# A change to a kernel

A Trainium2 kernel in raw Bass. Each change is traced through the code before it is run; then its result is given, and at the end why.

## The inputs

From the reference program:

~~~python
kernel_name = 'mk_flamingo_gated_d4_seqx_r8_7754f0'
~~~

The reference program's inputs, by name, type and shape:

~~~text
x: float32 [8, 56, 256]
ctx_2048: float32 [8, 1500, 256]
itok_BxS_0_1023: int32 [8, 56]
mask_BxS2_bk0: bool [8, 1500]
mask_BxSxS2_ff0: float32 [8, 56, 1500]
g_xattn: float32 [4]
g_ffn: float32 [4]
L0_xattn_norm_w: float32 [256]
L0_xattn_wq: float32 [256, 256]
L0_xattn_wk: float32 [256, 256]
L0_xattn_wv: float32 [256, 256]
L0_xattn_wo: float32 [256, 256]
L0_xattn_wg: float32 [256, 256]
L0_ffn_gate_w: float32 [16, 256]
L0_ffn_w1: float32 [16, 352, 256]
L0_ffn_w2: float32 [16, 256, 176]
L0_ffn_shared_w1: float32 [704, 256]
L0_ffn_shared_w2: float32 [256, 352]
L1_xattn_W_kvc: float32 [256, 64]
L1_xattn_W_dq: float32 [256, 96]
L1_xattn_W_uq: float32 [96, 2048]
L1_xattn_W_qr: float32 [96, 1024]
L1_xattn_W_uk: float32 [64, 2048]
L1_xattn_W_kr: float32 [64, 64]
L1_xattn_W_uv: float32 [64, 2048]
L1_xattn_W_o: float32 [2048, 256]
L1_ffn_w_router: float32 [256, 16]
L1_ffn_we1: float32 [16, 256, 128]
L1_ffn_we3: float32 [16, 256, 128]
L1_ffn_we2: float32 [16, 128, 256]
L1_ffn_ws1: float32 [256, 512]
L1_ffn_ws3: float32 [256, 512]
L1_ffn_ws2: float32 [512, 256]
L2_xattn_wq: float32 [256, 256]
L2_xattn_bq: float32 [256]
L2_xattn_wk: float32 [256, 256]
L2_xattn_bk: float32 [256]
L2_xattn_wv: float32 [256, 256]
L2_xattn_bv: float32 [256]
L2_xattn_wo: float32 [256, 256]
L2_xattn_bo: float32 [256]
L2_ffn_router_gate: float32 [8, 256]
L2_ffn_expert_gate_up: float32 [8, 256, 256]
L2_ffn_expert_down: float32 [8, 128, 256]
L3_xattn_W_fc: float32 [256, 256]
L3_xattn_b_fc: float32 [256]
L3_xattn_W_q: float32 [256, 256]
L3_xattn_b_q: float32 [256]
L3_xattn_W_k: float32 [256, 256]
L3_xattn_b_k: float32 [256]
L3_xattn_W_v: float32 [256, 256, 1, 1]
L3_xattn_b_v: float32 [256]
L3_ffn_router_w: float32 [256, 8]
L3_ffn_gate_up_w: float32 [8, 256, 256]
L3_ffn_down_w: float32 [8, 128, 256]
L3_ffn_shared_gate_w: float32 [256, 128]
L3_ffn_shared_up_w: float32 [256, 128]
L3_ffn_shared_down_w: float32 [128, 256]
~~~

## The kernel

This version passes the check below. Parts that the changes do not touch are left out, as marked.

~~~python
import numpy as np
from contextlib import ExitStack
import concourse.bass as bass
from concourse import mybir
NSUB = 8
NB, NQ, QP = 8, 56, 64
TT, D, KT = 4, 256, 2
NTOK = NB * QP
PR = 2 * NQ
NCTX, CH, NCH = 1500, 500, 3
CT, NCT = 125, 12
NH, NP, HD = 16, 8, 16
NEG = -1.0e30
MOE = [dict(I=96, U=36, E=16, K=6, per=2), dict(I=128, U=20, E=16, K=4, per=1),
       dict(I=128, U=8, E=8, K=2, per=1), dict(I=128, U=9, E=8, K=2, per=1)]
MOE_BASE = [0, 36, 56, 64]
LOOK, NW = 8, 9
GT, NG = 8, 7
GW = GT * NW
WB = NQ * NW
GR, NGT = 126, 4
R, QC, HDL = 64, 96, 128
SCALE1 = float(1.0 / np.sqrt(192.0).astype(np.float32))
def flamingo_kernel(nc, A, out):
# ... lines 25 to 28 left out
    with ctx:
        def sb(name, shape, dt=F32):
            return ctx.enter_context(nc.sbuf_tensor(name, shape, dt))
        sems = {}
        def sem(name):
            if name not in sems:
                sems[name] = ctx.enter_context(nc.semaphore(name))
            return sems[name]
# ... lines 37 to 42 left out
        qT = sb("qT", [128, KT, NTOK])
# ... lines 44 to 47 left out
        headmask = sb("headmask", [128, 2, NP])
# ... lines 49 to 72 left out
        Qb = same_place.enter_context(nc.sbuf_tensor("Qb", [128, 2, KT, 8 * QP], F32R))
# ... lines 74 to 77 left out
        same_place.enter_context(nc.sbuf_tensor("below_queries", [128, 6 * KT * NCTX], F32))
        wus_b = same_place.enter_context(nc.sbuf_tensor("wus_b", [128, 2, 2, KT, 2 * 128], F32R))
        same_place.close()
        win = sb("win", [128, 3 * 2 * KT * NCTX + 2 * KT * 8 * QP])
        same_place.enter_context(nc.sbuf_tensor("below_mixture", [128, KT * NCTX], F32))
        mix = lambda name, shape, dt: same_place.enter_context(nc.sbuf_tensor(name, shape, dt))
        hs = mix("hs", [128, 2, KT, NB * NQ], F32R)
# ... lines 85 to 87 left out
        sg = mix("sg", [128, 2, NB * NQ], F32)
        pb = mix("pb", [128, 2, NB * NQ], F32)
# ... lines 90 to 96 left out
        qlo = oT
# ... lines 98 to 105 left out
        segf = sb("segf", [128, NB * NQ])
        seg = qT[:, 0, 0:NB * NQ].bitcast(I32)
# ... lines 108 to 111 left out
        anyv = sb("anyv", [128, 2, 2, NQ])
# ... lines 113 to 141 left out
        PT1 = qT[0:GW, :, :].rearrange("p k n -> p (k n)")[:, 0:896].rearrange("p (g c) -> p g c", g=NG)
# ... lines 143 to 152 left out
        def real(y):
            return y.rearrange("p (b q) -> p b q", q=QP)[:, :, 0:NQ]
        ATT = {0: 0, 2: 1, 3: 2}
        NPROJ = {0: 12, 2: 12, 3: 18}
        PB = (0, 1, 2, 7)
# ... lines 158 to 161 left out
        def _(pool):
            def split_weights(m, src):
                split_count[0] += 1
                pool.wait_ge(sem("ws_lead"), split_count[0])
                nc.gpsimd.tensor_tensor(ws[:, m, 1, :, :], src, ws[:, m, 0, :, :].bitcast(F32), ALU.subtract
                                        ).then_inc(sem("ws_split"), 1)
            split_count = [0]
            def context_rest(l, b, pieces=range(4)):
                for j in pieces:
                    pool.wait_ge(sem("ctx_hi"), b * 4 + (32 * ATT[l] + j + 1))
                    pool.sem_inc(sem("waits_met"), 1)
# ... lines 173 to 178 stand in the diff
                    pool.sem_inc(sem("waits_met"), 1)
                    o, c = g // NCH, g % NCH
                    nc.gpsimd.tensor_tensor(SUP[:, 1, o, CH * c:CH * c + CH], sup_f[:, g % 2, :],
                                            SUP[:, 0, o, CH * c:CH * c + CH].bitcast(F32), ALU.subtract).then_inc(sem("sup_lo"), 1)
            def up_rest(l, q, u):
                I, base = MOE[l]["I"], MOE_BASE[l]
                pool.wait_ge(sem("up_lead"), u + (base + 1))
                pool.sem_inc(sem("waits_met"), 1)
                nc.gpsimd.tensor_tensor(wus[q][:, 1, :, 0:2 * I], wu[:, q, :, 0:2 * I], wus[q][:, 0, :, 0:2 * I].bitcast(F32),
                                        ALU.subtract).then_inc(sem("up_split"), 1)
            def down_rest(l, q, u):
                I, base = MOE[l]["I"], MOE_BASE[l]
                pool.wait_ge(sem("down_lead"), u + (base + 1))
                pool.sem_inc(sem("waits_met"), 1)
# ... lines 193 to 208 left out
                        split_weights((2, 0, 1)[u], w3[:, (0, 2, 3)[u]])
                if U > 12:
                    with pool.Fori(1, U // 4 - 1) as i:
                        for q in range(4):
                            up_rest(l, (q + 2) % 4, i * 4 + (q + 2))
                            down_rest(l, q, i * 4 + q)
                for u in range(U // 4 * 4 - 4, U):
                    one_unit(l, u)
                    if l in (1, 2) and NSUB > 2 * l + 2:
                        context_rest(l + 1, 0, (u % 4,))
# ... lines 219 to 226 stand in the diff
            pool.wait_ge(sem("rows_ready"), 1)
            pool.wait_ge(sem("w1_in"), 16 * 15)
            pool.wait_ge(sem("sub_done"), 2)
            def masks(b, bi):
                by9 = lambda y: y.rearrange("p (t j) -> p t j", j=NW)
                by72 = lambda y: y.rearrange("p (g n) -> p g n", g=NG)
                G_ = nc.gpsimd
                def step(k, ins):
                    ins.then_inc(sem("mask1_step"), 1)
                    pool.wait_ge(sem("mask1_step"), b * 7 + k)
                    pool.sem_inc(sem("waits_met"), 1)
                pool.wait_ge(sem("s1_sb"), b + 1)
                pool.sem_inc(sem("waits_met"), 1)
                step(1, G_.tensor_tensor(by9(kid), segf[:, bass.ds(b * NQ, NQ)].rearrange("p (t o) -> p t o", o=1).broadcast_to([128, NQ, NW]),
                                         jrow.rearrange("p (o j) -> p o j", o=1).broadcast_to([128, NQ, NW]), ALU.subtract))
                step(2, G_.tensor_scalar(valid, kid, -0.5, None, ALU.is_gt))
                step(3, G_.tensor_scalar(kid, kid, NCTX - 0.5, None, ALU.is_lt))
                step(4, G_.tensor_tensor(anyv[:, bi, 0, :], by9(valid)[:, :, 0], by9(kid)[:, :, NW - 1], ALU.mult))
                step(5, G_.tensor_tensor(valid, kid, valid, ALU.mult))
                step(6, G_.tensor_scalar(madd[bi], valid, -NEG, NEG, ALU.mult, ALU.add))
                step(7, G_.tensor_tensor(by72(madd[bi]), by72(madd[bi]), blk.rearrange("p (o n) -> p o n", o=1).broadcast_to([128, NG, GW]),
                                         ALU.add))
                G_.tensor_scalar(anyv[:, bi, 1, :], anyv[:, bi, 0, :], -1.0, 1.0, ALU.mult, ALU.add).then_inc(sem("mask1_made"), 1)
            with pool.Fori(0, NB // 2) as i:
                for bi in range(2):
                    b = i * 2 + bi
                    pool.wait_ge(sem("g_turned"), b + 1)
                    nc.gpsimd.tensor_copy(grow4[:, bi, :], grow[:, bass.ds(i * 8 + 4 * bi, NGT)]).then_inc(sem("row_copied"), 1)
                    pool.wait_ge(sem("row_copied"), b + 1)
                    pool.sem_inc(sem("waits_met"), 1)
                    for t in range(NGT):
                        pool.indirect_dma_start(out=G[:, bi, t, :], out_offset=None, in_=A["ctxrows"],
                                                in_offset=bass.IndirectOffsetOnAxis(
                                                    ap=grow4[0:GR, bi, t:t + 1].bitcast(U32), axis=0)
                                                ).then_inc(sem(f"g_in{bi}"), 16)
                    masks(b, bi)
            if NSUB > 3:
                pool.wait_ge(sem("sub_done"), 3)
                pool.dma_start(w2, A["w2"]).then_inc(sem("w2_in"), 16)
# ... lines 266 to 281 stand in the diff
        @block.sync
        def _(sp):
            def load_context(l, b):
                a = ATT[l]
                sp.wait_ge(sem("ctx_lo"), b * 4 + (32 * a + 4))
                sp.sem_inc(sem("waits_met"), 1)
                if l == 0:
                    sp.wait_ge(sem("mean_done"), b * 2 + 2)
                    sp.sem_inc(sem("waits_met"), 1)
                sp.dma_start(ctxT, A["ctxT"][b]).then_inc(sem("ctx_in"), 16)
# ... lines 292 to 294 left out
            for b in range(NB):
                sp.dma_start(x[QP * (b % 2):QP * (b % 2) + NQ, b // 2, :], A["x"][b]).then_inc(sem("x_in"), 16)
            for dst, name in ((ident[:, :], "ident"), (turned_ident[:, :], "turned_ident"), (spread[:, :], "spread"), (headmask[:, :, :], "headmask"), (cols[:, :], "cols"),
# ... lines 298 to 307 left out
            def attention_loads(l):
                def load_mask(i, bi):
                    b = i * 2 + bi
                    if l == 0:
                        sp.wait_ge(sem("mask_used"), b + 1)
                        sp.sem_inc(sem("waits_met"), 1)
                        sp.dma_start(maskraw[:, bi, :], A["mask0"][b].partition_broadcast(128)).then_inc(sem(f"mask_in{bi}"), 16)
                    if l == 2:
                        sp.wait_ge(sem("mask_used"), b + (8 + 1))
                        sp.sem_inc(sem("waits_met"), 1)
                        for half in range(2):
                            sp.dma_start(maskf[NQ * half:NQ * half + NQ, bi, :], A["mask2"][b]).then_inc(sem(f"mask_in{bi}"), 16)
# ... lines 320 to 326 left out
            def mixture_loads(l):
                s = 2 * l + 1
                I, U, base = MOE[l]["I"], MOE[l]["U"], MOE_BASE[l]
                def unit(q, u):
                    sp.wait_ge(sem("down_split"), u + (base + 1))
                    sp.sem_inc(sem("waits_met"), 1)
                    sp.dma_start(wu[:, q, :, 0:2 * I], A[f"up{l}"][u]).then_inc(sem(f"w_in{q}"), 16)
                    sp.dma_start(wd[0:I, q, :], A[f"down{l}"][u]).then_inc(sem(f"w_in{q}"), 16)
                def probabilities(u):
                    sp.wait_ge(sem("pb_used"), u)
                    sp.dma_start(pb[:, u % 2, :].rearrange("p (b q) -> p b q", q=NQ),
                                 A["prT"][u - 1].rearrange("(b q) -> b q", q=QP)[:, 0:NQ].partition_broadcast(128)
# ... lines 339 to 342 left out
                if s + 1 < NSUB and l + 1 in ATT:
# ... lines 344 to 351 left out
                if l == 3:
                    sp.wait_ge(sem("prT_sb"), 1)
                    sp.dma_start(A["prT"], qT[0:8, 0, :]).then_inc(sem("prT_out"), 16)
# ... lines 355 to 363 left out
            for s in range(NSUB):
                l = s // 2
                if s % 2 == 0 and l in ATT:
                    attention_loads(l)
                elif s % 2:
                    mixture_loads(l)
            sp.wait_ge(sem("sub_done"), NSUB)
            for b in range(NB):
                sp.dma_start(out[b], x[QP * (b % 2):QP * (b % 2) + NQ, b // 2, :]).then_inc(sem("stored"), 16)
            sp.wait_ge(sem("stored"), 16 * NB)
        @block.tensor
        def _(pe):
            n_tr = [0]
            def tokens_to_T(src, s=None):
                for t in range(TT):
                    if s is not None:
                        pe.wait_ge(sem("h_ready"), TT * s + t + 1)
                    for k in range(KT):
                        last = nc.tensor.transpose(P[6 + k][:, 128 * t:128 * t + 128],
                                                   src[:, t, 128 * k:128 * k + 128], ident[:, :])
                last.then_inc(sem("tr_psum"), 1)
                n_tr[0] += 1
            def wait_T(n=None):
                n = n or n_tr[0]
                pe.wait_ge(sem("tr_act"), n)
                pe.wait_ge(sem("tr_dve"), n)
            def three_passes(out, w, x, k, first, last):
                for j, (wi, xi) in enumerate(((0, 0), (0, 1), (1, 0))):
                    ins = nc.tensor.matmul(out, w(wi, k), x(xi, k), start=first and j == 0, stop=last and j == 2)
                return ins
            def attention(l, part):
                a = ATT[l]
# ... lines 396 to 402 stand in the diff
                        pass
                    elif g - 4 < pa:
                        pe.wait_ge(sem("k_hi"), B * pa + (na + g - 3))
                        pe.wait_ge(sem("k_lo"), B * pa + (na + g - 3))
                    else:
                        pe.wait_ge(sem("v_ready"), B * 6 + (nv + g - 3 - pa))
                def features(B, g, m, src, before, banks):
                    for o in range(KT):
                        for c in range(NCH):
                            if banks is PB:
                                bank_free(B, g, before)
                            for k in range(KT):
                                last = three_passes(P[banks[g % len(banks)]][:, 0:CH],
                                                    lambda wi, k: ws[:, m, wi, k, 128 * o:128 * o + 128],
                                                    lambda xi, k: src[:, xi, k, CH * c:CH * c + CH], k, k == 0, k == 1)
                            last.then_inc(sem("proj_done"), 1)
                            g += 1
                def project_first(B, before, banks=PB):
                    pe.wait_ge(sem("ctx_lo"), B * 4 + (32 * a + 8))
                    features(B, 0, 2 if l == 3 else 0, C, before, banks)
# ... lines 423 to 431 stand in the diff
                            c0 = CT * (2 * j + jj)
                            for k in range(KT):
                                last = three_passes(P[PB[g % 4]][0:CT, D * jj:D * jj + D],
                                                    lambda xi, k: src[:, xi, k, c0:c0 + CT],
                                                    lambda wi, k: ws[:, 1, wi, k, :], k, k == 0, k == 1)
                        last.then_inc(sem("proj_done"), 1)
                def scores(n, B, p):
                    if p == 0:
                        pe.wait_ge(sem("k_hi"), B * pa + (na + pa))
                        pe.wait_ge(sem("k_lo"), B * pa + (na + pa))
                        pe.wait_ge(sem("k_turned"), B * 4 + (32 * a + 4))
                        pe.wait_ge(sem("qb_ready"), B * 6 + (48 * a + 6))
# ... lines 444 to 450 stand in the diff
                        nc.tensor.matmul(P[c][0:PR, 0:CH], Qb[:, 1, o, e:e + PR], K[:, 1, o, cs] if p % 4 < 2 else K2[:, o, cs],
                                         start=False, stop=True).then_inc(sem("s_done"), 1)
                def turn(n, p):
                    pe.wait_ge(sem("exp_done"), n + 1)
                    for g in range(NCH):
                        if g == 0:
                            pe.wait_ge(sem("pt_act"), n * 2 + 1)
                        elif g == 1:
                            pe.wait_ge(sem("pt_dve"), n + 1)
                        else:
                            pe.wait_ge(sem("pt_act"), n * 2 + 2)
# ... lines 462 to 466 left out
                def values(n, B, p):
                    if p == 0:
                        pe.wait_ge(sem("v_ready"), B * 6 + (nv + 6))
# ... lines 470 to 478 left out
                def heads_to_rows(B, bi):
                    pe.wait_ge(sem("oT_sb"), B + (8 * a + 1))
                    for k in range(KT):
                        for e, turn_to in enumerate((ident, turned_ident)):
# ... lines 483 to 487 left out
                def batch(B, bi, more):
                    n0 = B * 8 + 64 * a
                    for p in range(NP - 1):
                        scores(n0 + (p + 1), B, p + 1)
                        turn(n0 + p, p)
                        if p >= 1:
                            values(n0 + (p - 1), B, p - 1)
                    if more:
                        project_first(B + 1, n0 + 8)
                    turn(n0 + 7, 7)
                    values(n0 + 6, B, 6)
                    values(n0 + 7, B, 7)
# ... lines 500 to 507 stand in the diff
                    project_first(0, None, (0, 1, 2, 3, 4, 5))
                    return
                if part == "support keys":
                    support_keys(0, None)
# ... lines 512 to 519 stand in the diff
                batch(NB - 2, 0, True)
                batch(NB - 1, 1, False)
            def mixture(l):
                I, U, base, E = MOE[l]["I"], MOE[l]["U"], MOE_BASE[l], MOE[l]["E"]
                wait_T()
                for t in range(TT):
                    for k in range(KT):
                        last = nc.tensor.matmul(P[5][:, 16 * t:16 * t + E], hT[:, k, 128 * t:128 * t + 128],
                                                gw[:, l, k, 0:E], start=k == 0, stop=k == 1)
                last.then_inc(sem("logits"), 1)
# ... lines 530 to 535 left out
                def up(q, u):
# ... lines 537 to 539 left out
                    for half in range(2):
                        for kk in range(KT):
                            last = three_passes(P[k + 2 * half][0:I, 0:NB * NQ],
# ... lines 543 to 677 left out
            for s in range(NSUB):
                l = s // 2
                if s % 2 == 0 and l in ATT:
                    if l:
                        pe.wait_ge(sem("acc_done"), MOE_BASE[l] + 2)
                    attention(l, "first")
# ... lines 684 to 694 left out
                a = ATT[l]
                wait_T()
                src = hT
                if l == 3:
# ... lines 699 to 705 left out
                    src = oT
# ... lines 707 to 713 left out
                for o in range(KT):
                    for k in range(KT):
                        last = nc.tensor.matmul(P[QBANK[l][o]][:, :], wq[:, k, 128 * o:128 * o + 128], src[:, k, :],
# ... lines 717 to 742 left out
        def _(act):
# ... lines 744 to 748 left out
            def root(dst, src, n):
                act.wait_ge(sem("var_ready"), n)
                nc.scalar.activation(dst, src, ACT.Sqrt).then_inc(sem("std_ready"), 1)
# ... lines 752 to 755 left out
            def weights_lead(l):
# ... lines 757 to 760 left out
                for m, src in {0: ((0, w0[:, 1]), (1, w0[:, 2])), 2: ((0, w2[:, 0]), (1, w2[:, 1])),
                               3: ((2, w3[:, 0]), (0, w3[:, 2]), (1, w3[:, 3]))}[l]:
                    nc.scalar.activation(ws[:, m, 0, :, :], src, ACT.Copy).then_inc(sem("ws_lead"), 1)
            def first_context(l):
                act.wait_ge(sem("ctx_in"), 16 * (8 * ATT[l] + 1))
                for j in range(4):
                    context_lead(l, 0, j)
            def attention(l, part):
                a = ATT[l]
                na = (0, 48, 96)[a]
                pa = NPROJ[l] - 6
                pd = (0, 96, 192)[a]
                def leads(B, g, banks=PB):
                    for o in range(KT):
                        for c in range(NCH):
                            act.wait_ge(sem("proj_done"), B * NPROJ[l] + (pd + g + 1))
                            src = P[banks[g % len(banks)]][:, 0:CH]
                            if l == 3 and g < FIRST:
                                nc.scalar.activation(SUP[:, 0, o, CH * c:CH * c + CH], src, ACT.Relu,
                                                     bias=cols[:, 6 + o:7 + o]).then_inc(sem("k_hi"), 1)
                            elif l == 0:
                                nc.scalar.activation(K[:, 0, o, CH * c:CH * c + CH], src, ACT.Copy).then_inc(sem("k_hi"), 1)
                            else:
                                col = 4 + o if l == 2 else 10 + o
                                nc.scalar.activation(K[:, 0, o, CH * c:CH * c + CH], src, ACT.Identity, bias=cols[:, col:col + 1]
                                                     ).then_inc(sem("k_hi"), 1)
                            g += 1
                def keys_turned(B):
                    act.wait_ge(sem("k_hi"), B * pa + (na + pa))
# ... lines 790 to 802 left out
                def batch(i, bi, more):
                    B = i * 2 + bi
                    n0 = i * 16 + (64 * a + 8 * bi)
                    for p in range(NP - 1):
                        turned(n0 + p, p, (0,))
                        exps(n0 + (p + 1), bi, p + 1)
                        turned(n0 + p, p, (2,))
# ... lines 810 to 812 left out
                                act.wait_ge(sem("proj_done"), B * NPROJ[l] + (pd + NPROJ[l]))
# ... lines 814 to 816 left out
                    turned(n0 + 7, 7)
                    if more and l < 3:
                        keys_turned(B + 1)
                    act.wait_ge(sem("pv_done"), n0 + (8 + 2))
                    act.wait_ge(sem("o_taken"), B + (8 * a + 1))
                    src = P[5][:, :].rearrange("p (s n) -> p s n", s=4)[:, :, 0:PR].rearrange("p s (e q) -> p s e q", q=NQ)
                    dst = oTs[:, :, :].rearrange("p j (s n) -> p (j s) n", n=2 * QP).rearrange("p s (e q) -> p s e q", q=QP)[:, :, :, 0:NQ]
                    nc.scalar.activation(dst, src, ACT.Copy
                                         ).then_inc(sem("oT_sb"), 1)
                    if more:
# ... lines 827 to 829 left out
                        exps(n0 + 8, 1 - bi, 0)
                if part == "first":
# ... lines 832 to 851 left out
            def mixture(l):
# ... lines 853 to 858 left out
                def silu(k, u):
                    act.wait_ge(sem("act_ready"), u + (base + 1))
                    if l == 3 and u > 0:
                        act.wait_ge(sem("pb_used"), u + 2)
                        src = sg[0:I, k, :]
                    else:
                        act.wait_ge(sem("gu_done"), u * 2 + (2 * base + 5))
                        src = P[k][0:I, 0:NB * NQ]
                    nc.scalar.activation(sg[0:I, k, :], src, ACT.Silu).then_inc(sem("silu_done"), 1)
                def lead(k, u):
                    act.wait_ge(sem("down_done"), u + (base + 3))
                    act.wait_ge(sem("gu_taken"), u + (base + 3))
                    nc.scalar.activation(real(act_b[0:I, k, 0, :]), sg[0:I, k, :].rearrange("p (b q) -> p b q", q=NQ), ACT.Copy
# ... lines 872 to 884 left out
            def window():
# ... lines 886 to 903 left out
                def take_queries(b, bi):
                    nc.scalar.activation(qb1[bi], qeff[:, bass.ds(b, 1), :, :].rearrange("p b h q -> p q (b h)"),
                                         ACT.Copy).then_inc(sem("qb1_sb"), 1)
                def take_keys(b, bi):
                    act.wait_ge(sem("kvn_psum"), b + 1)
                    src = P[2][0:GW, 0:NG * R].rearrange("p (g n) -> p g n", g=NG)
                    for j in range(2):
                        nc.scalar.activation(kvn[bi][:, :, R * j:R * j + R], src, ACT.Copy)
# ... lines 912 to 939 left out
            for s in range(NSUB):
# ... lines 941 to 955 left out
                if s % 2 == 0 and l in ATT:
                    attention(l, "first")
                transposed(hT, cols[:, 0:1] if s == 0 else 1.0)
                if s % 2:
                    nc.scalar.activation(hs[:, 0, 0, :].rearrange("p (b q) -> p b q", q=NQ), real(P[6][:, :]), ACT.Copy
                                         ).then_inc(sem("hs_lead"), 1)
                    if s + 1 < NSUB and l + 1 in ATT:
# ... lines 963 to 984 left out
        def _(dve):
# ... lines 986 to 991 left out
            def signal(name, n=1):
                signals[0] += 1
                V.memset(flags[:, signals[0]:signals[0] + 1], 0.0).then_inc(sem(name), n)
            def wide(col, n):
                return col.rearrange("p (t o) -> p t o", o=1).broadcast_to([128, TT, n])
            def transposed(dst, scale=None):
                n_tr[0] += 1
                dve.wait_ge(sem("tr_psum"), n_tr[0])
                if scale is None:
                    V.tensor_copy(dst[:, 1, :], P[7][:, :]).then_inc(sem("tr_dve"), 1)
                else:
                    V.tensor_scalar(dst[:, 1, :], P[7][:, :], scale, None, ALU.mult).then_inc(sem("tr_dve"), 1)
# ... lines 1004 to 1008 left out
            def layer_norm(announce):
# ... lines 1010 to 1015 left out
                inverse_root(V.tensor_scalar(sm[:, 0, :], mv[:, :, 1], 1e-5, None, ALU.add))
                for t in range(TT):
                    last = V.tensor_scalar(h[:, t, :], x[:, t, :], mv[:, t, 0:1], sm[:, 2, t:t + 1],
                                           ALU.subtract, ALU.mult)
# ... lines 1020 to 1023 left out
            def fake_quantise(w):
                magic = 12582912.0
                step(V.tensor_reduce(sm[:, 4, :], w[:, :, :], AX.X, ALU.max, apply_absolute_value=True))
                step(V.tensor_scalar(sm[:, 5, :], sm[:, 4, :], 1.0 / 127.0, 1e-8, ALU.mult, ALU.max))
                step(V.reciprocal(sm[:, 6, :], sm[:, 5, :]))
                step(V.tensor_tensor(w[:, :, :], w[:, :, :], wide(sm[:, 6, :], D), ALU.mult))
                step(V.tensor_scalar(w[:, :, :], w[:, :, :], magic, magic, ALU.add, ALU.subtract))
                step(V.tensor_scalar(w[:, :, :], w[:, :, :], 127.0, -127.0, ALU.min, ALU.max))
                return V.tensor_tensor(w[:, :, :], w[:, :, :], wide(sm[:, 5, :], D), ALU.mult)
            def add_gated(g, tiles, y):
                return V.scalar_tensor_tensor(x[:, tiles, :], y, tg[:, g:g + 1], x[:, tiles, :], ALU.mult, ALU.add)
            def add_banks(g):
                for j in range(2):
                    last = add_gated(g, slice(2 * j, 2 * j + 2), P[j][:, :].rearrange("p (t d) -> p t d", t=2))
                last.then_inc(sem("sub_done"), 1)
                dve.wait_ge(sem("sub_done"), 2 * g + 1)
            def residual(g, y):
                V.scalar_tensor_tensor(x[:, :, :].rearrange("p t d -> p (t d)"), y, tg[:, g:g + 1],
                                       x[:, :, :].rearrange("p t d -> p (t d)"), ALU.mult, ALU.add
                                       ).then_inc(sem("sub_done"), 1)
                dve.wait_ge(sem("sub_done"), (2 * g + 1) if g < 4 else 2 * (g - 4) + 2)
            def attention(l, part):
                a = ATT[l]
# ... lines 1047 to 1063 stand in the diff
                            dve.wait_ge(sem("k_hi"), B * pa + (na + g + 1))
                            src = P[banks[g % len(banks)]][:, 0:CH]
                            cs = slice(CH * c, CH * c + CH)
                            if l == 3 and g < FIRST:
                                dve.wait_ge(sem("sup_lo"), B * 6 + (g + 1))
                                ins = V.tensor_scalar(sup_f[:, g % 2, :], src, cols[:, 6 + o:7 + o], 0.0, ALU.add, ALU.max)
                            else:
                                for rest, r in ((K[0:64, 1, o, cs], slice(0, 64)), (K2[64:128, o, cs], slice(64, 128))):
                                    lead = K[r, 0, o, cs].bitcast(F32)
                                    if l == 0:
                                        ins = V.tensor_tensor(rest, src[r], lead, ALU.subtract)
                                    else:
                                        col = 4 + o if l == 2 else 10 + o
# ... lines 1077 to 1084 stand in the diff
                                      P[PB[g % 4]][0:CT, :]).then_inc(sem("v_ready"), 1)
                def mean(B, k):
                    V.tensor_reduce(meanT[:, k, bass.ds(B, 1)], ctxT[:, k, :], AX.X, ALU.add).then_inc(sem("mean_done"), 1)
                def mask(B, i, bi):
                    if l == 0:
                        dve.wait_ge(sem(f"mask_in{bi}"), i * 16 + 16)
                        V.tensor_scalar(maskf[:, bi, :], maskraw[:, bi, :].bitcast(U8), -NEG, NEG, ALU.mult, ALU.add
                                        ).then_inc(sem("mask_made"), 1)
                        dve.wait_ge(sem("mask_made"), B + 1)
                    if l == 2:
                        dve.wait_ge(sem(f"mask_in{bi}"), i * 32 + 16 * 4 + 32)
                def maxima(n, B, bi, p):
                    r = p % 4
                    dve.wait_ge(sem("t_done"), n * 3 + 9)
                    for c in range(NCH):
                        dve.wait_ge(sem("s_done"), n * 3 + (c + 1))
                        dve.sem_inc(sem("waits_met"), 1)
                        o = Sb[0:PR, p % 2, CH * c:CH * c + CH]
                        if l == 3:
                            V.tensor_scalar(o, P[c][0:PR, 0:CH], 1.0, None, ALU.mult, ALU.max,
                                            accum_out=mx[0:PR, r, c:c + 1]).then_inc(sem("s_taken"), 1)
                        else:
                            V.tensor_tensor_reduce(o, P[c][0:PR, 0:CH], maskf[0:PR, bi, CH * c:CH * c + CH], 1.0, -3.0e38,
                                                   ALU.add, ALU.max, mx[0:PR, r, c:c + 1]).then_inc(sem("s_taken"), 1)
                    dve.wait_ge(sem("s_taken"), n * 3 + (3 + 3))
# ... lines 1110 to 1120 left out
                def normalise(B, i, bi):
# ... lines 1122 to 1124 left out
                    for e in range(2):
                        src = P[5][QP * e:QP * e + QP, 0:D].rearrange("q (p c) -> q p c", c=32)[:, :, HD * e:HD * e + HD]
                        dst = onat[QP * bi:QP * bi + QP, bass.ds(i, 1), :].rearrange("q o (p c) -> q (o p) c", c=32)[:, :, HD * e:HD * e + HD]
                        last = V.tensor_tensor(dst, src, factors[QP * e:QP * e + QP, :].rearrange("q (p o) -> q p o", o=1).broadcast_to([QP, NP, HD]),
                                               ALU.mult)
                    last.then_inc(sem("o_taken"), 1)
                def batch(i, bi, more):
                    B = i * 2 + bi
                    n0 = i * 16 + (64 * a + 8 * bi)
                    for p in range(NP - 1):
                        maxima(n0 + (p + 1), B, bi, p + 1)
                        if p == NP - 2 and l < 3:
                            V.memset(flags[:, 100:101], 0.0).then_inc(sem("mask_used"), 1)
                        turned(n0 + p, p)
                        if more and l == 0 and p in (3, 5):
                            if p == 3:
# ... lines 1141 to 1166 stand in the diff
                    mean(0, 1)
                with dve.Fori(0, NB // 2 - 1) as i:
                    batch(i, 0, True)
                    batch(i, 1, True)
                batch(NB // 2 - 1, 0, True)
                batch(NB // 2 - 1, 1, False)
                dve.wait_ge(sem("o_taken"), 8 * (a + 1) + 1)
            def routing_scores(l):
                E, K, U, per = (MOE[l][k] for k in ("E", "K", "U", "per"))
                def L(j):
# ... lines 1177 to 1180 left out
                src = P[5][:, 0:64].rearrange("p (t e) -> p t e", t=TT)[:, :, 0:E]
                if l < 3:
                    step(V.tensor_reduce(s4(8), src, AX.X, ALU.max))
                    V.tensor_tensor(L(1), src, wide(s4(8), E), ALU.subtract).then_inc(sem("lg_ready"), 1)
                    dve.wait_ge(sem("lg_exp"), l + 1)
                    step(V.tensor_reduce(s4(9), L(2), AX.X, ALU.add))
                    step(V.reciprocal(s4(10), s4(9)))
                    step(V.tensor_tensor(L(0), L(2), wide(s4(10), E), ALU.mult))
                else:
                    step(V.tensor_copy(L(0), src))
                    signal("lg_ready")
            def routing_weights(l):
# ... lines 1193 to 1200 left out
                step(V.tensor_tensor(L(3), L(0), top8[:, :, K - 1:K].broadcast_to([128, TT, E]), ALU.is_gt))
                step(V.tensor_tensor(L(4), L(0), top8[:, :, K - 1:K].broadcast_to([128, TT, E]), ALU.is_equal))
                step(V.tensor_reduce(s4(11), L(3), AX.X, ALU.add))
                step(V.tensor_scalar(s4(12), s4(11), -1.0, float(K), ALU.mult, ALU.add))
                step(V.memset(lg[:, 8, :, :], 1.0))
                for t in range(TT):
                    last = V.tensor_tensor_scan(lg[:, 5, t, 0:E], lg[:, 8, t, 0:E], lg[:, 4, t, 0:E], 0.0, ALU.mult, ALU.add)
                step(last)
                step(V.tensor_tensor(L(6), L(5), wide(s4(12), E), ALU.is_le))
                step(V.tensor_tensor(L(6), L(6), L(4), ALU.mult))
                step(V.tensor_tensor(L(6), L(6), L(3), ALU.add))
                if l == 3:
                    dve.wait_ge(sem("lg_exp"), 4)
                    V.tensor_tensor(L(9), L(6), L(2), ALU.mult).then_inc(sem("cw_ready"), 1)
# ... lines 1215 to 1218 left out
                    V.tensor_copy(qT[0:8, 0, :], P[4][0:8, :]).then_inc(sem("prT_sb"), 1)
                    return
                step(V.tensor_tensor(L(9), L(6), L(0), ALU.mult))
                if l in (1, 2):
                    step(V.tensor_reduce(s4(13), L(9), AX.X, ALU.add))
                    step(V.reciprocal(s4(14), s4(13)))
                    step(V.tensor_tensor(L(9), L(9), wide(s4(14), E), ALU.mult))
                    if l == 1:
                        step(V.tensor_scalar(L(9), L(9), K / (K + 1.0), None, ALU.mult))
# ... lines 1228 to 1233 left out
            def mixture(l):
                I, U, base = MOE[l]["I"], MOE[l]["U"], MOE_BASE[l]
                by_batch = lambda y: y.rearrange("p (b q) -> p b q", q=NQ)
# ... lines 1237 to 1243 left out
                for k in range(2):
                    for e in range(2):
                        last = V.memset(act_b[:, k, e, :].rearrange("p (b q) -> p b q", q=QP)[:, :, NQ:QP].bitcast(F32), 0.0)
# ... lines 1247 to 1250 left out
                def scale(k, u):
# ... lines 1252 to 1254 left out
                    V.tensor_tensor(sg[0:I, k, :], P[k][0:I, 0:NB * NQ], pb[:, k, :], ALU.mult).then_inc(sem("pb_used"), 1)
                def activate(k, u):
# ... lines 1257 to 1260 left out
                    ups = P[2 + k][0:I, 0:NB * NQ]
                    dve.wait_ge(sem("silu_done"), u + (base + 1))
                    V.tensor_tensor(sg[0:I, k, :], sg[0:I, k, :], ups, ALU.mult).then_inc(sem("gu_taken"), 1)
# ... lines 1264 to 1266 left out
                def accumulate(k, u):
                    dve.wait_ge(sem("down_done"), u + (base + 5))
                    dve.wait_ge(sem("acc_done"), u + (base + 2))
                    for t in range(TT):
                        last = V.scalar_tensor_tensor(acc[:, t, :], P[4 + 2 * k + t // 2][:, D * (t % 2):D * (t % 2) + D],
                                                      cw[:, t, bass.ds(u, 1)], acc[:, t, :], ALU.mult, ALU.add)
# ... lines 1273 to 1288 left out
            def gather_rows():
# ... lines 1290 to 1293 left out
                step(V.tensor_tensor(gidx[0:GR, 0, :], gidx[0:GR, 0, :], gidx[0:GR, 2, :], ALU.add))
                step(V.memset(grow[:, :], 0))
                V.tensor_copy(grow[0:GR, :], gidx[0:GR, 0, :]).then_inc(sem("rows_ready"), 1)
            def window():
# ... lines 1298 to 1300 left out
                V.memset(ocT[:, :, :].rearrange("p h (b q) -> p h b q", q=QP)[:, :, :, NQ:QP], 0.0).then_inc(sem("pre1_dve"), 1)
                for hh in range(NH):
# ... lines 1303 to 1305 left out
                    step(V.tensor_tensor(dst, b8(P[hh % 4][64:128, :]), b8(cosq[64:128, :]), ALU.mult))
                    step(V.tensor_tensor(rope2[64:128, :], P[4 + hh % 4][64:128, :], sinq[64:128, :], ALU.mult))
                    V.tensor_tensor(dst, dst, b8(rope2[64:128, :]), ALU.add).then_inc(sem("qr_taken"), 1)
                by9 = lambda y: y.rearrange("p (t j) -> p t j", j=NW)
                by72 = lambda y: y.rearrange("p (g n) -> p g n", g=NG)
                def compressed_keys(b, bi):
                    dve.wait_ge(sem("kv_psum"), b + 1)
                    dve.wait_ge(sem("mask1_made"), b + 1)
                    V.tensor_tensor(by9(kvm)[0:R], by9(P[0][0:R, 0:WB]), anyv[0:R, bi, 0, :].rearrange("p (t o) -> p t o", o=1).broadcast_to([R, NQ, NW]),
                                    ALU.mult).then_inc(sem("kvm_made"), 1)
                    dve.wait_ge(sem("kvm_made"), b + 1)
                    V.scalar_tensor_tensor(by9(keff[bi])[0:R], anyv[0:R, bi, 1, :].rearrange("p (t o) -> p t o", o=1).broadcast_to([R, NQ, NW]),
                                           mkv[0:R, bass.ds(b, 1)], by9(kvm)[0:R], ALU.mult, ALU.add).then_inc(sem("kv_sb"), 1)
                def rotations(b):
                    dve.wait_ge(sem("kr_psum"), b + 1)
                    dve.wait_ge(sem("cs_sb"), b + 1)
                    V.tensor_tensor(prod, P[1][:, 0:WB], csT, ALU.mult).then_inc(sem("prod_sb"), 1)
                def batch(i, bi, more):
                    b = i * 2 + bi
                    bc = lambda y: y.rearrange("p (g o) -> p g o", o=1).broadcast_to([128, NG, GW])
# ... lines 1326 to 1329 left out
                    own(1, V.tensor_tensor(P1, P[3][:, 0:WB], madd[bi], ALU.add))
# ... lines 1331 to 1333 left out
                    own(3, V.tensor_reduce(sm1[:, 1, :], by72(P1), AX.X, ALU.add))
                    own(4, V.reciprocal(sm1[:, 2, :], sm1[:, 1, :]))
                    V.tensor_tensor(by72(P1), by72(P1), bc(sm1[:, 2, :]), ALU.mult).then_inc(sem("p1_sb"), 1)
# ... lines 1337 to 1340 left out
                    for e in range(2):
                        for j, m in ((0, 4), (1, 3)):
                            src = P[6 + j][64 * e:64 * e + 64, 0:128 * m].rearrange("p (t h x) -> p h t x", h=8, x=2)[:, :, :, e]
                            last = V.tensor_copy(ocT[64 * e:64 * e + 64, :, bass.ds(b * QP + GT * 4 * j, GT * m)], src)
# ... lines 1345 to 1356 left out
            V.memset(mx[:, :, :], -1.0e29).then_inc(sem("s_taken"), 3)
            signal("t_done", 12)
            signal("pv_done", 2)
            signal("ctx_lo", 4)
            signal("mean_done", 2)
            signal("sup_lo", 2)
            signal("g_turned", 2)
            signal("mask_used", 2)
            signal("down_done", 4)
            signal("act_ready", 2)
            signal("acc_done", 2)
            signal("pt_act", 2)
            for name in ("pt_dve", "o_taken", "keff_sb"):
                signal(name)
            signal("p1_taken", 2)
            signal("s1_sb", 2)
            signal("pb_used", 2)
            signal("gu_done", 4)
            signal("gu_taken", 2)
            signal("down_split", 4)
            dve.wait_ge(sem("x_in"), 16 * NB)
            for s in range(NSUB):
                l = s // 2
                layer_norm(s not in (0, 4))
                if s == 0:
                    for t in range(TT):
                        step(V.tensor_tensor_reduce(tmp[:, t, :], h[:, t, :], h[:, t, :], 1.0, 0.0, ALU.mult, ALU.add,
                                                    sm[:, 3, t:t + 1]))
                    inverse_root(V.tensor_scalar(sm[:, 0, :], sm[:, 3, :], 1.0 / D, 1e-6, ALU.mult, ALU.add))
                    step(V.tensor_tensor(h[:, :, :], h[:, :, :], wide(sm[:, 2, :], D), ALU.mult))
                if s == 4:
                    step(fake_quantise(h))
                if s in (0, 4):
                    signal("h_ready", TT)
# ... lines 1391 to 1401 left out
                a = ATT[l]
                attention(l, "first")
                if l == 3:
# ... lines 1405 to 1409 left out
                    signal("ref_sb")
                dve.wait_ge(sem("q_psum"), a + 1)
                for o in range(KT):
                    if l == 0:
                        step(V.tensor_scalar(qT[:, o, :], P[QBANK[l][o]][:, :], 0.25, None, ALU.mult))
                    else:
                        col = (2 if l == 2 else 8) + o
                        step(V.tensor_scalar(qT[:, o, :], P[QBANK[l][o]][:, :], cols[:, col:col + 1], 0.25, ALU.add, ALU.mult))
                if l == 0:
                    dve.wait_ge(sem("w2T_psum"), 1)
                    for m in range(2):
                        step(V.tensor_copy(w2T[:, 2 * m:2 * m + 2, :].rearrange("p k d -> p (k d)"), P[3 + m][:, :]))
                signal("q_sb")
                for k in range(KT):
                    step(V.tensor_copy(Qb[:, 0, k, :], qT[:, k, :]))
# ... lines 1425 to 1430 stand in the diff
                flat = tmp[:, :, :].rearrange("p t d -> p (t d)")
                row = lambda r: rows[:, r, :].rearrange("p (o d) -> p o d", o=1).broadcast_to([128, TT, D])
                if l == 0:
                    signal("o_ready")
                    transposed(oT)
                    dve.wait_ge(sem("gate_ready"), 2)
                    dve.wait_ge(sem("out_psum"), 1)
                    for j in range(2):
                        step(V.tensor_tensor(tmp[:, 2 * j:2 * j + 2, :].rearrange("p t d -> p (t d)"),
                                             tmp[:, 2 * j:2 * j + 2, :].rearrange("p t d -> p (t d)"), P[j][:, :], ALU.mult))
                    dve.wait_ge(sem("tg_ready"), 1)
                    residual(0, flat)
                if l == 2:
                    step(V.tensor_tensor(onat[:, :, :], onat[:, :, :], row(0), ALU.add))
# ... lines 1445 to 1451 left out
def _consts():
# ... lines 1453 to 1455 left out
    c["spread"] = np.concatenate([c["ident"][0:NQ], c["ident"][QP:QP + NQ]])
    mask = (np.arange(128)[:, None] // HD == np.arange(NP)[None, :]).astype(np.float32)
    c["headmask"] = np.stack([mask, np.roll(mask, 64, axis=0)], axis=1)
# ... lines 1459 to 1464 left out
    for b in range(NB):
        q[QP * b:QP * b + NQ] = c["rope"][0:NQ]
# ... lines 1467 to 1472 left out
    first = np.tile((np.arange(NB * NGT) // NGT * NCTX).astype(np.float32)[None, :], (GR, 1))
    c["gconst"] = np.stack([j, first], axis=1)
# ... lines 1475 to 1477 left out
def kernel(**inputs):
# ... lines 1479 to 1482 left out
    m = {k: c[k] for k in ("ident", "turned_ident", "spread", "headmask", "cosq", "sinq", "blk", "jrow", "wstk", "gconst")}
# ... lines 1484 to 1544 left out
    out = nc.dram_tensor("out_x", (NB, NQ, D), mybir.dt.float32, kind="ExternalOutput").ap()
# ... lines 1546 to 1548 left out
~~~

## The check

Each version is built for the chip and then run in the instruction-level simulator with its race detector on. The run must end, and the outputs must be finite and agree with the reference within bounds. A version can fail by a data race, a semaphore race, a deadlock, NaN or inf, wrong values, a read of memory that it has not written, or a refusal by the build. The simulator fills memory that was never written with NaN and refuses most reads of bytes that still belong to an earlier tile.

## Change 1, to the kernel above

~~~diff
--- before.py
+++ after.py
@@ -173,6 +173,23 @@
                     o, c0 = j // 2, NCTX // 2 * (j % 2)
                     nc.gpsimd.tensor_tensor(C[:, 1, o, c0:c0 + NCTX // 2], ctxT[:, o, c0:c0 + NCTX // 2],
                                             C[:, 0, o, c0:c0 + NCTX // 2].bitcast(F32), ALU.subtract).then_inc(sem("ctx_lo"), 1)
+            def queries(l, b):
+                if isinstance(b, int):
+                    pool.wait_ge(sem("qlo_sb"), ATT[l] + 1)
+                else:
+                    pool.wait_ge(sem("s_done"), b * 24 + 192 * ATT[l])
+                pool.sem_inc(sem("waits_met"), 1)
+                for k in range(KT):
+                    for e, src in enumerate((qT, qlo)):
+                        nc.gpsimd.tensor_tensor(Qb[:, e, k, 0:8 * NQ].rearrange("p (e q) -> p e q", e=8),
+                                                src[:, k, bass.ds(b * QP, NQ)].rearrange("p (o q) -> p o q", o=1).broadcast_to([128, 8, NQ]),
+                                                headmask[:, e, :].rearrange("p (e o) -> p e o", o=1).broadcast_to([128, 8, NQ]),
+                                                ALU.mult).then_inc(sem("qb_ready"), 1)
+                pool.wait_ge(sem("qb_ready"), b * 6 + (48 * ATT[l] + 4))
+                pool.sem_inc(sem("waits_met"), 1)
+                for k in range(KT):
+                    nc.gpsimd.tensor_tensor(Qb[:, 1, k, 0:8 * NQ], Qb[:, 0, k, 0:8 * NQ].bitcast(F32), Qb[:, 1, k, 0:8 * NQ].bitcast(F32),
+                                            ALU.add).then_inc(sem("qb_ready"), 1)
             def support_rest(b):
                 for g in range(FIRST):
                     pool.wait_ge(sem("k_lo"), b * 12 + (96 + g + 1))
@@ -219,8 +236,10 @@
             split_weights(0, w0[:, 1])
             split_weights(1, w0[:, 2])
             context_rest(0, 0)
+            queries(0, 0)
             with pool.Fori(1, NB) as b:
                 context_rest(0, b)
+                queries(0, b)
             if NSUB > 1:
                 first_units(0)
                 other_units(0)
@@ -266,16 +285,20 @@
                 first_units(1)
                 other_units(1)
             if NSUB > 4:
+                queries(2, 0)
                 with pool.Fori(1, NB) as b:
                     context_rest(2, b)
+                    queries(2, b)
             if NSUB > 5:
                 first_units(2)
                 other_units(2)
             if NSUB > 6:
                 support_rest(0)
+                queries(3, 0)
                 with pool.Fori(1, NB) as b:
                     context_rest(3, b)
                     support_rest(b)
+                    queries(3, b)
             if NSUB > 7:
                 first_units(3)
                 other_units(3)
@@ -396,7 +419,10 @@
                 na, nv, pd = (0, 48, 96)[a], 48 * a, (0, 96, 192)[a]
                 pa = NPROJ[l] - 6
                 def bank_free(B, g, before):
-                    if g < 4:
+                    if g >= pa + 4 and PB[g % 4] < 3:
+                        first = 64 * a if before is None else before
+                        pe.wait_ge(sem("s_taken"), first * 3 + (3 + PB[g % 4] + 1))
+                    elif g < 4:
                         if before is not None and PB[g] < 3:
                             pe.wait_ge(sem("s_taken"), before * 3 + (3 - 2 + PB[g]))
                     elif before is None and g < FIRST + 4:
@@ -423,9 +449,9 @@
                 def support_keys(B, before):
                     pe.wait_ge(sem("sup_lo"), B * 6 + 8)
                     features(B, FIRST, 0, SUP, before, PB)
-                def project_rest(B, before):
+                def project_rest(B, before, js):
                     src = SUP if l == 3 else C
-                    for j in range(6):
+                    for j in js:
                         g = pa + j
                         bank_free(B, g, before)
                         for jj in range(2):
@@ -444,7 +470,7 @@
                     for c in range(NCH):
                         pe.wait_ge(sem("s_taken"), n * 3 + (c + 1))
                         if p == 0:
-                            g = max(g for g in range(pa + 6) if PB[g % 4] == c)
+                            g = max(g for g in range(pa, pa + 4) if PB[g % 4] == c)
                             pe.wait_ge(sem("v_ready"), B * 6 + (nv + g - pa + 1))
                         o, e, cs = p // 4, PR * (p % 4), slice(CH * c, CH * c + CH)
                         nc.tensor.matmul(P[c][0:PR, 0:CH], Qb[:, 0, o, e:e + PR], K[:, 0, o, cs], start=True, stop=False)
@@ -500,8 +526,9 @@
                     if more:
                         if l == 3:
                             support_keys(B + 1, n0 + 8)
-                        project_rest(B + 1, n0 + 8)
+                        project_rest(B + 1, n0 + 8, range(4))
                         scores(n0 + 8, B + 1, 0)
+                        project_rest(B + 1, n0 + 8, range(4, 6))
                     heads_to_rows(B, bi)
                 if part == "first":
                     pe.wait_ge(sem("ws_split"), (2, 4, 7)[a])
@@ -512,8 +539,9 @@
                     return
                 pe.wait_ge(sem("k_hi"), na + FIRST)
                 pe.wait_ge(sem("k_lo"), na + FIRST)
-                project_rest(0, None)
+                project_rest(0, None, range(4))
                 scores(64 * a, 0, 0)
+                project_rest(0, None, range(4, 6))
                 with pe.Fori(0, NB // 2 - 1) as i:
                     batch(i * 2, 0, True)
                     batch(i * 2 + 1, 1, True)
@@ -1047,17 +1075,6 @@
                 pd = (0, 96, 192)[a]
                 na = (0, 48, 96)[a]
                 pa = NPROJ[l] - 6
-                def queries(B):
-                    for k in range(KT):
-                        for e, src in enumerate((qT, qlo)):
-                            V.tensor_tensor(Qb[:, e, k, 0:8 * NQ].rearrange("p (e q) -> p e q", e=8),
-                                            src[:, k, bass.ds(B * QP, NQ)].rearrange("p (o q) -> p o q", o=1).broadcast_to([128, 8, NQ]),
-                                            headmask[:, e, :].rearrange("p (e o) -> p e o", o=1).broadcast_to([128, 8, NQ]),
-                                            ALU.mult).then_inc(sem("qb_ready"), 1)
-                    dve.wait_ge(sem("qb_ready"), B * 6 + (48 * a + 4))
-                    for k in range(KT):
-                        V.tensor_tensor(Qb[:, 1, k, 0:8 * NQ], Qb[:, 0, k, 0:8 * NQ].bitcast(F32), Qb[:, 1, k, 0:8 * NQ].bitcast(F32),
-                                        ALU.add).then_inc(sem("qb_ready"), 1)
                 def rests(B, g, banks=PB):
                     for o in range(KT):
                         for c in range(NCH):
@@ -1077,8 +1094,8 @@
                                         ins = V.scalar_tensor_tensor(rest, src[r], cols[r, col:col + 1], lead, ALU.add, ALU.subtract)
                             ins.then_inc(sem("k_lo"), 1)
                             g += 1
-                def take_values(B):
-                    for j in range(6):
+                def take_values(B, js):
+                    for j in js:
                         g = pa + j
                         dve.wait_ge(sem("proj_done"), B * NPROJ[l] + (pd + g + 1))
                         V.tensor_copy(v[0:CT, 2 * j:2 * j + 2, :].rearrange("p j d -> p (j d)"),
@@ -1141,26 +1158,26 @@
                                 dve.wait_ge(sem("ctx_in"), B * 16 + 32)
                             mean(B + 1, p // 4)
                     if more:
-                        queries(B + 1)
                         rests(B + 1, 0)
                     turned(n0 + 7, 7)
                     inverse_sums(B, bi)
                     if more:
                         if l == 3:
                             rests(B + 1, FIRST)
-                        take_values(B + 1)
+                        take_values(B + 1, range(4))
                         mask(B + 1, i + bi, 1 - bi)
                         maxima(n0 + 8, B + 1, 1 - bi, 0)
+                        take_values(B + 1, range(4, 6))
                     normalise(B, i, bi)
                 if part == "first":
                     rests(0, 0, (0, 1, 2, 3, 4, 5))
                     if l == 3:
                         rests(0, FIRST)
                     return
-                queries(0)
-                take_values(0)
+                take_values(0, range(4))
                 mask(0, 0, 0)
                 maxima(64 * a, 0, 0, 0)
+                take_values(0, range(4, 6))
                 if l == 0:
                     dve.wait_ge(sem("ctx_in"), 16)
                     mean(0, 0)
@@ -1425,6 +1442,7 @@
                 step(V.tensor_tensor(qT2[:, :, :], qT[:, :, :], Qb[:, 0, :, :].bitcast(F32), ALU.subtract))
                 for r in (0, 64):
                     step(V.tensor_copy(qlo[64 - r:128 - r, :, :], qT2[r:r + 64, :, :]))
+                signal("qlo_sb")
                 if l == 3:
                     step(add_gated(3, slice(0, TT), rows[:, 2, :].rearrange("p (o d) -> p o d", o=1).broadcast_to([128, TT, D])))
                 attention(l, "pairs")
~~~

### Trace

1. Hunks in the diff's order.
- Pool gains `queries(l, b)`: reads `qT`, `qlo`, `headmask`, writes `Qb`; waits `qlo_sb` or `s_done`; increments `qb_ready` six times.
- Pool calls it in layers 0, 2 and 3, once before each loop and once per trip.
- PE `bank_free`: new first arm for `g >= pa + 4` in banks 0 to 2, waiting on `s_taken`.
- `project_rest` takes `js`.
- PE `scores`, `p == 0`: the `v_ready` wait looks at `range(pa, pa + 4)` only.
- PE batches and prologue: `project_rest` 0..3, `scores`, `project_rest` 4..5.
- DVE `queries` is removed.
- DVE `take_values` takes `js`; 0..3 before `maxima`, 4..5 after it.
- DVE signals `qlo_sb` after the `qlo` copies.

2. Pool `queries`, first call. Are `qT`, `qlo` and the DVE's own `Qb` scratch finished? The DVE runs `step(V.tensor_copy(Qb[:, 0, k, :], ...))`, then `qT2` from `Qb`, then `step(V.tensor_copy(qlo[...]))`, each a `step`, then `signal("qlo_sb")`. Pool waits `qlo_sb >= ATT[l] + 1`, which is 1, 2, 3 for layers 0, 2, 3, one signal per layer. The inputs are written before the first read, and the DVE touches `Qb` no more in that layer.

3. Pool `queries`, later trips. It overwrites `Qb` while PE may still read the previous batch. The wait is `s_done >= b * 24 + 192 * ATT[l]`. `scores` gives three increments per pair; eight pairs make 24. For b = 1, layer 0: 24, meaning pairs 0 to 7 complete. For b = 7 in layer 2: 168 + 192 = 360, equal to pairs 0..119. PE matmuls complete in program order (the Trainium skill, TensorE: matmul and the clock gate), so earlier matmuls reading `Qb` are done too. The reuse is covered.

4. Inside the function, the last two adds read what the first four wrote, possibly early on the Q7 cores. `pool.wait_ge(sem("qb_ready"), b * 6 + (48 * ATT[l] + 4))` closes that: four increments, then two more, six per batch and 48 per layer. `scores` waits `B * 6 + (48 * a + 6)`; the total agrees.

5. Operand legality: all are SBUF tensors, two inputs, broadcast patterns of three dims like those in `masks`. GpSimd touches no PSUM here. `Qb` is F32R output as `C` is in `context_rest`.

6. Deadlock by the move? Trip b: `context_rest(0, b)`, then `queries(0, b)`, which needs pairs of batch b-1. PE issues `scores(n0 + 7)` in the loop of batch b-1, before `project_rest` and `scores(n0 + 8)`, which needs these queries. `project_first(B + 1)` needs `ctx_lo` of batch b, given earlier in the same trip. In layer 3, `support_rest(b)` precedes `queries`; its `k_lo` comes from `rests(B + 1, 0)`, which the DVE reaches after maxima of pair n0 + 7. No cycle appears in the printed lines.

7. Prologue in layer 0, by hand. `pa = 6`, `PB = (0, 1, 2, 7)`. j = 0..5 gives g = 6..11 and banks 2, 7, 0, 1, 2, 7. `scores(0, 0, 0)` writes banks 0, 1, 2. Its `v_ready` waits use `max` over g = 6..9: bank 0 has g = 8, so 3; bank 1 has g = 9, so 4; bank 2 has g = 6, so 1. Values j = 0..3 in those banks are taken before scores land, so that part holds.

8. j = 4, g = 10, bank 2, after `scores`. The new arm gives `first = 64 * a = 0`, wait `s_taken >= 0 * 3 + (3 + 2 + 1) = 6`. The initial memset gives 3, `maxima(0)` gives 4, 5, 6 for c = 0, 1, 2. So bank 2's scores were read before the projection overwrites them. j = 5, g = 11, bank 7: the last arm waits `v_ready >= 0 + 11 - 3 - 6 = 2`, j = 1 taken. Both writes are safe on entry. For layer 3, `pa = 12`, g = 16 and 17 land in banks 0 and 1 with waits 3n + 4 and 3n + 5, also right.

9. What follows j = 4 in bank 2? After `project_rest(0, None, range(4, 6))`, PE enters `batch(0, 0, True)` and its first call is `scores(n0 + 1, B, 1)`. With p = 1 the `if p == 0` waits on `k_hi`, `qb_ready` and `v_ready` are all skipped. The only wait is `s_taken >= n * 3 + (c + 1)`; with n = 1 and c = 2 that is 6. That is the very value j = 4 itself already waited for, so it is satisfied at once. The next instruction is `nc.tensor.matmul(P[c][0:PR, 0:CH], ..., start=True, ...)` into bank 2.

10. Who reads bank 2's j = 4 values? The DVE, in `take_values(0, range(4, 6))`, placed after `maxima(64 * a, 0, 0, 0)`: it waits `proj_done` for g = 10, then `V.tensor_copy(v[0:CT, 8:10, :]..., P[PB[g % 4]][0:CT, :]).then_inc(sem("v_ready"), 1)`. That increment takes `v_ready` to 5. Does PE wait for 5 or more before overwriting bank 2? The j = 5 wait is 2. The first wait for 6 is in `values` at `p == 0`, called as `values(n0 + (p - 1), ...)` only when `p >= 1`, after `scores(n0 + 1)` and `scores(n0 + 2)`. `turn` also comes after `scores(n0 + 1)`. Nothing orders the DVE read before the PE write.

11. Could `s_taken` order it indirectly? `maxima(0)` makes s_taken 6 before the DVE issues `take_values` 4..5; reaching 6 says nothing about the later read. `maxima(1)` follows it, but scores of pair 1 do not wait for that. In the old order the values were all taken under the `v_ready` wait at `p == 0`, over `range(pa + 6)`; the narrowed range drops that for j = 4.

12. In later batches `heads_to_rows` stands between, with `pe.wait_ge(sem("oT_sb"), B + (8 * a + 1))`. ACT gives that after `o_taken >= B + (8 * a + 1)`, which, with the initial signal, is the previous batch's `normalise`; it does not cover the new values. In layer 3 banks 0 and 1 (j = 4, 5) are exposed the same way, at c = 0 and c = 1. Lines 483 to 487 are unseen, but the prologue does not pass through them.

13. The consequence: a PE write and a DVE read of one bank without order. The Trainium skill, page PSUM, says such same-bank accesses of two engines are not arbitrated and raise an error. Stale or overwritten values in `v` would also follow, but the detector meets the race first.

14. Forecast: the Pool move looks sound, and no deadlock or illegal operand was found. The deciding fault is bank 2 in layer 0, already in the prologue: `scores(n0 + 1)` can overwrite values that `take_values(0, range(4, 6))` has not copied. A data race is expected.

Verdict before the run: it fails with a data race (chance of passing: 4 in 100).

### Result

The version failed with a data race.

~~~text
PsumBankConflict: PSUM bank conflict (core 0): DVE READ(P2) and the earlier PE WRITE(P2) both use PSUM bank 2, partitions 0-31, and nothing orders them: the earlier instruction is PE instruction #148 and engine DVE is only synchronized with PE instructions through #130.
Prior Instruction I-1508 :  PE Matmult out=[dt.float32@P2_set:[[512, 112], [1, 500]]] in=[dt.float32r@K_set+4000:[[6000, 128], [1, 500]], dt.float32r@Qb_set+1136:[[2048, 128], [1, 112]]] start_tensor_calc=False stop_tensor_calc=True tile_size=(128, 128) tile_position=(0, 0)  update:S[s_done]++1
Current Instruction I-12209 : DVE TensorCopy wait:S[proj_done]>=11 out=[dt.float32@v_set+2048:[[3072, 125], [1, 512]]] in=[dt.float32@P2_set:[[512, 125], [1, 512]]]  update:S[v_ready]++1
~~~

## Trying a fix

Steps 9 and 10 found this: DVE TensorCopy, `proj_done` >= 11, writing `v_set+2048`, is j = 4; PE instruction #148 is `scores` p = 1, c = 2, in bank 2. PE must wait for `v_ready` there, per bank, which also covers layer 3's banks 0 and 1.

~~~diff
--- before.py
+++ after.py
@@ -473,4 +473,8 @@
                             g = max(g for g in range(pa, pa + 4) if PB[g % 4] == c)
                             pe.wait_ge(sem("v_ready"), B * 6 + (nv + g - pa + 1))
+                        if p == 1:
+                            for g in range(pa + 4, pa + 6):
+                                if PB[g % 4] == c:
+                                    pe.wait_ge(sem("v_ready"), B * 6 + (nv + g - pa + 1))
                         o, e, cs = p // 4, PR * (p % 4), slice(CH * c, CH * c + CH)
                         nc.tensor.matmul(P[c][0:PR, 0:CH], Qb[:, 0, o, e:e + PR], K[:, 0, o, cs], start=True, stop=False)
~~~

The new waits ask for `v_ready` 5 in bank 2 for layers 0 and 2, and 5 and 6 in banks 0 and 1 for layer 3, plus the batch offset. The DVE gives them after `maxima` of pair 0 and before that of pair 1, and PE has already issued both projections, so no cycle arises. A fault on a left-out line, such as the banks of `heads_to_rows`, remains the risk, but a pass is likely. Chance of passing: 88 in 100.

The patched version passed the check.

The pass confirms that copying j = 4 and 5 before the pair-1 scores of their banks ends the reported conflict; it does not test each wait alone, and the patched version was not run on a chip. The patch cures the fault. The projections of j = 4 and 5 still follow the pair-0 scores, and the Pool queries stay; only the pair-1 scores into a bank that holds such values wait for its copy. By the printed lines, one wait for all six `v_ready` counts of the batch after `project_rest` 4..5 would also do, with more order; it was not run. In the forecast, "plus the batch offset" omits `nv`: for B = 0 layer 2 waits for 53, layer 3 for 101 and 102.

## Why change 1 failed

A projection's bank may be overwritten only after its copy: `proj_done` orders the DVE after the projection, not PE after the copy. Before the change, `range(pa + 6)` made the pair-0 scores in bank 2 of layer 0 wait for `v_ready` 5. By the Trainium skill's PSUM page, two engines on one bank and quadrant are not arbitrated and raise an error. A chip is not safe: accesses collide where they meet, or `v` loses values where PE comes first.

The trace in hindsight. Steps 9 and 10 decided it, and both hold. The recounts agree too: `v_ready` 5 for j = 4, `s_taken` 6 in step 8, 360 for pairs 0 to 119 in step 3.

Step 11 is false in "the values were all taken under the `v_ready` wait": over `range(pa + 6)` in layer 0 that wait reached 5, so five of six were covered; j = 5, in bank 7, was not. Step 13 says too much in "would also follow": `v` is wrong only if PE reaches bank 2 before the copy has ended.

Step 12's exposure in later batches is likely only, since `heads_to_rows` is partly left out. In layer 3's first batch it follows from the printed lines, for `heads_to_rows` does not stand between. The failing run stopped earlier, and the patch adds waits in both places. Step 2 leans on `step`, whose body is left out. The pass of the patched version, which keeps the Pool queries, supports steps 2 to 6 in the simulator.

To carry over. When a projection is moved behind a bank's first scores, check that the next write into that bank is ordered after the copy of the moved values, by its own wait or an earlier one, and not merely after the read of the earlier scores.
